# A change to a kernel

A Trainium2 kernel in raw Bass. Each change is traced through the code before it is run; then its result is given, and at the end why.

## The inputs

The reference program's inputs, by name, type and shape:

~~~text
x: float32 [32, 128, 128]
cond_1024: float32 [32, 128]
fside_Bx1x1024x16_0: float32 [32, 1, 128, 16]
itok_B_14_1018: int32 [32]
L0_cond_W_f: float32 [128, 128]
L0_cond_b_f: float32 [128]
L0_cond_W_i: float32 [128, 128]
L0_cond_b_i: float32 [128]
L0_cond_W_h: float32 [128, 128]
L0_cond_b_h: float32 [128]
L1_cond_W_router: float32 [8, 256]
L1_cond_router_bias: float32 [8]
L1_cond_s_w1: float32 [2, 256, 128]
L1_cond_s_w3: float32 [2, 256, 128]
L1_cond_s_w2: float32 [2, 128, 256]
L1_cond_r_w1: float32 [8, 128, 128]
L1_cond_r_w2: float32 [8, 128, 128]
L2_cond_W: float32 [128, 128]
L2_cond_fc_bias: float32 [128]
~~~

## The kernel

This version passes the check below. Parts that the changes do not touch are left out, as marked.

~~~python
import concourse.bass as bass
from concourse import mybir
from contextlib import ExitStack
B, S, D = 32, 128, 128
R = 16
E = 8
SHARED = 2
GB = 4
N = GB * S
GROUPS = B // GB
PAD = S + 1
EPS = 1e-8
# ... lines 13 to 20 left out
class Step:
    def __init__(self, start, register=None, step=2):
        self.start, self.register, self.step = start, register, step
    def plus(self, n):
        return Step(self.start + n, self.register, self.step)
    @property
    def runs(self):
        return self.register is not None or 0 <= self.start < GROUPS
    @property
    def first(self):
        return self.register is None and self.start == 0
    @property
    def parity(self):
        return self.start % 2
    def count(self, per_group, k):
        if self.register is None:
            return self.start * per_group + k
        return self.register * (self.step * per_group) + (self.start * per_group + k)
def build(nc, xT, condT, fsT, fsR, itok, wfT, bf, wiT, bi, whT, bh, wrT, rbias, s1T, s3T, s2T, r1T, r2T, wlT, fcb,
# ... lines 40 to 42 left out
    with ExitStack() as ctx:
        def sb(name, shape, dt=F32):
            return ctx.enter_context(nc.sbuf_tensor(name, shape, dt))
        def sem(name):
            return ctx.enter_context(nc.semaphore(name))
# ... lines 48 to 59 left out
        block_mask = sb("block_mask", [128, N])
# ... lines 61 to 64 left out
        eps_col = sb("eps_col", [128, 1])
        ones = sb("ones", [128, 128])
        scan_mask = sb("scan_mask", [128, GB * PAD])
        tok_i = sb("tok_i", [128, B], I32)
        tok_f = sb("tok_f", [128, B])
        keep = sb("keep", [128, B])
        all_zero = sb("all_zero", [128, B])
        hit_a = sb("hit_a", [128, B])
        hit_b = sb("hit_b", [128, B])
# ... lines 74 to 80 stand in the diff
        inp = sb("inp", [128, N])
        cand = sb("cand", [128, N])
        gate_sum = sb("gate_sum", [128, N])
        log_sum = sb("log_sum", [128, N])
        inv_sum = sb("inv_sum", [128, N])
        forget_norm = sb("forget_norm", [128, N])
        input_norm = sb("input_norm", [128, N])
        new_info = sb("new_info", [128, N])
        log_ret = sb("log_ret", [128, GB * PAD])
        log_cum = sb("log_cum", [128, GB * PAD])
        log_scale = sb("log_scale", [128, N])
        scaling = sb("scaling", [128, N])
        retained = sb("retained", [128, N])
        scaled = sb("scaled", [128, GB * PAD])
        scaled_cum = sb("scaled_cum", [128, GB * PAD])
        hidden = sb("hidden", [128, N])
        x1 = [sb(f"x1_{p}", [128, N]) for p in range(2)]
        x1_hi = [sb(f"x1_hi{p}", [128, N], F32R) for p in range(2)]
        x1_lo = [sb(f"x1_lo{p}", [128, N], F32R) for p in range(2)]
# ... lines 100 to 108 left out
        gates_T = sb("gates_T", [128, N], F32R)
        silu = [sb(f"silu{p}", [128, N]) for p in range(2)]
        h_shared = sb("h_shared", [128, SU, N])
        gelu = [sb(f"gelu{p}", [128, N]) for p in range(3)]
        h_gated = [sb(f"h_gated{p}", [128, N]) for p in range(3)]
        x2 = sb("x2", [128, N])
        x2_hi = sb("x2_hi", [128, N], F32R)
        x2_lo = sb("x2_lo", [128, N], F32R)
        v_in = sb("v_in", [128, GB * R])
        v_parts = sb("v_parts", [128, 2, GB * R], F32R)
        u_in = sb("u_in", [128, 128])
        z1 = sb("z1", [128, N])
        act2 = sb("act2", [128, N])
        x3 = sb("x3", [128, N])
# ... lines 123 to 133 stand in the diff
        setup_step, cond_routed, route_cond_ready = sem("setup_step"), sem("cond_routed"), sem("route_cond_ready")
        x_hi_ready, x_lo_ready, gates_mm = sem("x_hi_ready"), sem("x_lo_ready"), sem("gates_mm")
        forget_ready, inp_ready, cand_ready = sem("forget_ready"), sem("inp_ready"), sem("cand_ready")
        gate_sum_ready, log_sum_ready, inv_sum_ready = sem("gate_sum_ready"), sem("log_sum_ready"), sem("inv_sum_ready")
        forget_norm_ready, input_norm_ready = sem("forget_norm_ready"), sem("input_norm_ready")
        new_info_ready, log_ret_ready, log_cum_ready = sem("new_info_ready"), sem("log_ret_ready"), sem("log_cum_ready")
        log_scale_ready, scaling_ready, retained_ready = sem("log_scale_ready"), sem("scaling_ready"), sem("retained_ready")
        scaled_ready, scaled_cum_ready, hidden_ready = sem("scaled_ready"), sem("scaled_cum_ready"), sem("hidden_ready")
        x1_ready, x1_hi_ready, x1_lo_ready = sem("x1_ready"), sem("x1_hi_ready"), sem("x1_lo_ready")
        route_mm, logits_ready, score_ready = sem("route_mm"), sem("logits_ready"), sem("score_ready")
        gate_step, gate_parts_ready = sem("gate_step"), sem("gate_parts_ready")
        gates_T_mm, gates_T_ready = sem("gates_T_mm"), sem("gates_T_ready")
        shared_mm, silu_ready, h_shared_ready = sem("shared_mm"), sem("silu_ready"), sem("h_shared_ready")
        expert_mm, gate_mm, gelu_ready = sem("expert_mm"), sem("gate_mm"), sem("gelu_ready")
        h_gated_ready, down_mm = sem("h_gated_ready"), sem("down_mm")
        x2_ready, x2_hi_ready, x2_lo_ready = sem("x2_ready"), sem("x2_hi_ready"), sem("x2_lo_ready")
        v_hi_ready, v_lo_ready = sem("v_hi_ready"), sem("v_lo_ready")
        z1_mm, z1_ready, linear_mm, act2_ready = sem("z1_mm"), sem("z1_ready"), sem("linear_mm"), sem("act2_ready")
        x3_ready, out_ready = sem("x3_ready"), sem("out_ready")
        block = ctx.enter_context(nc.Block())
        GATE_STEPS = 24
        SETUP_STEPS = 11
        SMALL = 10
        TURNS = (GROUPS - 4) // 2
        def columns(g, width):
            return bass.ds(g.count(width, 0), width)
        def column(g, per_group, j):
            return bass.ds(g.count(per_group, j), 1)
# ... lines 162 to 170 stand in the diff
                    for half in range(2):
# ... lines 172 to 181 stand in the diff
            sp.dma_start(w_raw[:, WL, :], wlT).then_inc(wup_loaded, 16)
            sp.dma_start(v_in[:], fsT[:, 0:GB * R]).then_inc(v_loaded, 16)
            for half in range(2):
# ... lines 185 to 190 stand in the diff
                step(Step(2, turn))
            step(Step(GROUPS - 3))
            step(Step(GROUPS - 2))
            step(Step(GROUPS - 1))
            sp.wait_ge(out_ready, GROUPS)
            sp.dma_start(outT[:, (GROUPS - 1) * N:GROUPS * N], out_sb[:]).then_inc(out_stored, 16)
            sp.wait_ge(out_stored, 16 * (GROUPS + 1))
        @block.scalar
        def _(act):
# ... lines 200 to 212 left out
            def gates(g):
                if g.first:
                    act.wait_ge(small_loaded, 16 * SMALL)
                act.wait_ge(gates_mm, g.count(3, 1))
                nc.scalar.activation(forget[:], bank[0][:], ACT.Sigmoid, bias=biases[:, 0:1]).then_inc(forget_ready, 1)
                act.wait_ge(gates_mm, g.count(3, 2))
                if not g.first:
                    act.wait_ge(input_norm_ready, g.count(1, 0))
                nc.scalar.activation(inp[:], bank[1][:], ACT.Sigmoid, bias=biases[:, 1:2]).then_inc(inp_ready, 1)
                act.wait_ge(gates_mm, g.count(3, 3))
# ... lines 223 to 245 stand in the diff
                nc.scalar.activation(score[:], logits[:], ACT.Sigmoid).then_inc(score_ready, 1)
            def shared(g):
                nc.scalar.preload_act_table_set("silu_and_others")
                for s in range(SU):
                    act.wait_ge(shared_mm, g.count(SU, s + 1))
# ... lines 251 to 258 stand in the diff
                    elif e == 0 and not g.first:
                        act.wait_ge(h_gated_ready, g.count(E, 0))
                    nc.scalar.activation(gelu[e % 3][:], bank[e % 3][:], ACT.Gelu).then_inc(gelu_ready, 1)
            def linear(g):
                if g.runs:
                    if g.first:
                        act.wait_ge(setup_step, SETUP_STEPS)
                    act.wait_ge(linear_mm, g.count(1, 1))
                    if not g.first:
                        act.wait_ge(x3_ready, g.count(1, 0))
                    for j in range(GB):
                        last = nc.scalar.activation(act2[:, j * S:(j + 1) * S], LINEAR[:, j * S:(j + 1) * S], ACT.Gelu,
# ... lines 271 to 289 stand in the diff
                step(Step(2, turn))
            step(Step(GROUPS - 3))
            step(Step(GROUPS - 2))
            step(Step(GROUPS - 1))
            linear(Step(GROUPS - 1))
        @block.gpsimd
        def _(pool):
            nc.gpsimd.memset(ones[:], 1.0).then_inc(consts_ready, 1)
# ... lines 298 to 313 stand in the diff
                    pool.wait_ge(pads_ready, 4)
                nc.gpsimd.tensor_tensor(scaled[:].rearrange("p (b s) -> p b s", b=GB)[:, :, 1:PAD],
# ... lines 316 to 323 stand in the diff
            def output(g):
                if g.runs:
                    pool.wait_ge(act2_ready, g.count(1, 1))
                    pool.wait_ge(x2_ready, g.count(1, 1))
                    nc.gpsimd.tensor_tensor(x3[:], x2[:], act2[:], ALU.add).then_inc(x3_ready, 1)
                    pool.wait_ge(x3_ready, g.count(1, 1))
                    pool.wait_ge(out_stored, g.count(16, 16))
                    if g.first:
                        pool.wait_ge(setup_step, SETUP_STEPS)
                    nc.gpsimd.tensor_tensor(out_sb[:].rearrange("p (b s) -> p b s", b=GB),
                                            x3[:].rearrange("p (b s) -> p b s", b=GB),
# ... lines 335 to 352 stand in the diff
                step(Step(2, turn))
            step(Step(GROUPS - 3))
            step(Step(GROUPS - 2))
            step(Step(GROUPS - 1))
            output(Step(GROUPS - 1))
# ... lines 358 to 368 stand in the diff
                dve.wait_ge(forget_ready, g.count(1, 1))
# ... lines 370 to 378 stand in the diff
                if not g.first:
                    dve.wait_ge(retained_ready, g.count(1, 0))
                nc.vector.tensor_tensor_scan(log_cum[:], scan_mask[:], log_ret[:], 0.0, ALU.mult, ALU.add)\
                    .then_inc(log_cum_ready, 1)
                dve.wait_ge(log_cum_ready, g.count(1, 1))
                nc.vector.tensor_tensor(seq(log_scale), seq(log_cum)[:, :, S:PAD].to_broadcast([128, GB, S]),
                                        seq(log_cum)[:, :, 0:S], ALU.subtract).then_inc(log_scale_ready, 1)
            def recurrence(g):
                dve.wait_ge(scaled_ready, g.count(1, 1))
                nc.vector.tensor_tensor_scan(scaled_cum[:], scan_mask[:], scaled[:], 0.0, ALU.mult, ALU.add)\
                    .then_inc(scaled_cum_ready, 1)
                dve.wait_ge(scaled_cum_ready, g.count(1, 1))
                dve.wait_ge(retained_ready, g.count(1, 1))
                if not g.first:
                    dve.wait_ge(x1_ready, g.count(1, 0))
                for j in range(GB):
                    last = nc.vector.scalar_tensor_tensor(
                        hidden[:, j * S:(j + 1) * S], retained[:, j * S:(j + 1) * S], cond[:, column(g, GB, j)],
                        scaled_cum[:, j * PAD + 1:(j + 1) * PAD], ALU.mult, ALU.add)
                last.then_inc(hidden_ready, 1)
            def split_x1(g):
                dve.wait_ge(x1_ready, g.count(1, 1))
                nc.vector.tensor_copy(x1_hi[g.parity][:], x1[g.parity][:]).then_inc(x1_hi_ready, 1)
            def route_logits(g):
                dve.wait_ge(route_mm, g.count(1, 1))
                if g.first:
                    dve.wait_ge(route_cond_ready, 1)
                nc.vector.tensor_tensor(logits[:], ROUTE[:, 0:GB * E], route_cond[:, columns(g, GB * E)], ALU.add)\
# ... lines 407 to 420 left out
            def choose(g, link, a, src):
# ... lines 422 to 424 left out
                link(nc.vector.tensor_reduce(t1["first" + a][:], t8["ranked" + a][:], AX.X, ALU.max))
                link(tt(t8["one" + a][:], t8["ranked" + a][:], wide(t1["first" + a]), ALU.is_equal))
            def choose_first(g):
                link = gate_link(g, 1)
                dve.wait_ge(score_ready, g.count(1, 1))
                if not g.first:
                    dve.wait_ge(gates_T_mm, g.count(1, 0))
                link(tt(t8["biased"][:], sc, per_expert(route_bias), ALU.add))
                choose(g, link, "1", "biased")
            def choose_second(g):
                link = gate_link(g, 7)
                link(nc.vector.scalar_tensor_tensor(t8["rest"][:], t8["one1"][:], -BIG, t8["biased"][:],
                                                    ALU.mult, ALU.add))
                choose(g, link, "2", "rest")
            def gates_of_chosen(g):
                link = gate_link(g, 13)
                link(tt(t8["chosen"][:], t8["one1"][:], t8["one2"][:], ALU.add))
                link(tt(t8["kept"][:], t8["chosen"][:], sc, ALU.mult))
                link(nc.vector.tensor_reduce(t1["denom"][:], t8["kept"][:], AX.X, ALU.add))
                link(nc.vector.tensor_scalar(t1["denom_eps"][:], t1["denom"][:], 1e-9, None, ALU.add))
                link(nc.vector.reciprocal(t1["inv_denom"][:], t1["denom_eps"][:]))
                link(nc.vector.tensor_scalar(t1["valid"][:], t1["denom"][:], 1e-9, None, ALU.is_gt))
                link(tt(t1["gain_valid"][:], t1["inv_denom"][:], t1["valid"][:], ALU.mult))
                link(nc.vector.tensor_scalar(t1["fallback"][:], t1["valid"][:], -0.5, 0.5, ALU.mult, ALU.add))
                link(tt(t8["gate_a"][:], t8["kept"][:], wide(t1["gain_valid"]), ALU.mult))
                link(tt(t8["even"][:], t8["chosen"][:], wide(t1["fallback"]), ALU.mult))
                link(tt(t8["gate"][:], t8["gate_a"][:], t8["even"][:], ALU.add))
                link(nc.vector.tensor_copy(gate_parts[:, :, 0:E], t8["gate"][:]))
                tt(gate_parts[:, :, E:2 * E], t8["gate"][:], gate_parts[:, :, 0:E].bitcast(F32), ALU.subtract)\
                    .then_inc(gate_parts_ready, 1)
            def gates_out(g):
                dve.wait_ge(gates_T_mm, g.count(1, 1))
                if not g.first:
                    dve.wait_ge(gate_mm, g.plus(-1).count(E, E))
                nc.vector.tensor_copy(gates_T[:], ROUTE[:]).then_inc(gates_T_ready, 1)
            def shared(g, s):
                dve.wait_ge(silu_ready, g.count(SU, s + 1))
                if s == 0 and not g.first:
                    dve.wait_ge(down_mm, g.plus(-1).count(E, E))
                nc.vector.scalar_tensor_tensor(h_shared[:, s, :], silu[s % 2][:], 1.0 / SHARED,
                                               PAIRS[s][1][:], ALU.mult, ALU.mult)\
                    .then_inc(h_shared_ready, 1)
            def expert(g, e):
                dve.wait_ge(gelu_ready, g.count(E, e + 1))
# ... lines 469 to 471 left out
                nc.vector.tensor_tensor(h_gated[e % 3][:], gelu[e % 3][:], GATE[e % 2][:], ALU.mult)\
                    .then_inc(h_gated_ready, 1)
            def residual2(g):
                dve.wait_ge(down_mm, g.count(E, E))
                if not g.first:
                    dve.wait_ge(x3_ready, g.count(1, 0))
                nc.vector.scalar_tensor_tensor(x2[:], ACC[:], 1.0 / 4, x1[g.parity][:], ALU.mult, ALU.add)\
# ... lines 479 to 482 left out
                nc.vector.tensor_tensor(x2_lo[:], x2[:], x2_hi[:].bitcast(F32), ALU.subtract).then_inc(x2_lo_ready, 1)
            def split_v(g):
                dve.wait_ge(v_loaded, g.count(16, 16))
                if not g.first:
# ... lines 487 to 489 left out
                nc.vector.tensor_tensor(v_parts[:, 1, :], v_in[:], v_parts[:, 0, :].bitcast(F32), ALU.subtract)\
                    .then_inc(v_lo_ready, 1)
            def mask_z1(g):
                if g.runs:
                    dve.wait_ge(z1_mm, g.count(1, 1))
                    nc.vector.tensor_tensor(z1[:], block_mask[:], LOWRANK[:], ALU.mult).then_inc(z1_ready, 1)
# ... lines 496 to 500 left out
            nc.vector.memset(eps_col[:], EPS).then_inc(pads_ready, 1)
            nc.vector.memset(log_ret[:], 0.0).then_inc(pads_ready, 1)
            nc.vector.memset(scaled[:], 0.0).then_inc(pads_ready, 1)
            link(nc.vector.memset(scan_mask[:], 1.0))
            nc.vector.memset(seq(scan_mask)[:, :, 0:1], 0.0).then_inc(pads_ready, 1)
            dve.wait_ge(w0_loaded, 48)
            nc.vector.tensor_copy(w_hi[:, 0:W1, :], w_raw[:, 0:W1, :]).then_inc(w0_split, 1)
            split_x(Step(0))
            dve.wait_ge(w0_split, 1)
            nc.vector.tensor_tensor(w_lo[:, 0:W1, :], w_raw[:, 0:W1, :], w_hi[:, 0:W1, :].bitcast(F32), ALU.subtract)\
                .then_inc(w0_split, 1)
            dve.wait_ge(small_loaded, 16 * SMALL)
            nc.vector.tensor_scalar(keep[:], cond[:], KEEP, None, ALU.is_lt).then_inc(keep_ready, 1)
            link(nc.vector.tensor_copy(tok_f[:], tok_i[:]))
            link(nc.vector.tensor_scalar(hit_a[:], tok_f[:], index[:, 0:1], None, ALU.is_equal))
            link(nc.vector.tensor_scalar(hit_b[:], tok_f[:], index[:, 1:2], None, ALU.is_equal))
            link(nc.vector.tensor_tensor(hit_a[:], hit_a[:], hit_b[:], ALU.add))
            link(nc.vector.tensor_scalar(bias2[:], cond[:], biases[:, 3:4], None, ALU.add))
# ... lines 519 to 524 stand in the diff
                nc.vector.tensor_copy(w_hi[:, a:b, :], w_raw[:, a:b, :]).then_inc(wup_split, 1)
                dve.wait_ge(wup_split, 1 if a == W1 else 3)
                nc.vector.tensor_tensor(w_lo[:, a:b, :], w_raw[:, a:b, :], w_hi[:, a:b, :].bitcast(F32), ALU.subtract)\
# ... lines 528 to 533 stand in the diff
            link(nc.vector.tensor_tensor(hit_b[:], all_zero[:], hit_a[:], ALU.mult))
            dve.wait_ge(cond_routed, 1)
            nc.vector.tensor_copy(route_cond[:], bank[7][:, 0:B * E]).then_inc(route_cond_ready, 1)
            nc.vector.tensor_tensor(gain[:], hit_b[:], keep[:], ALU.max).then_inc(keep_ready, 1)
            dve.wait_ge(keep_ready, 2)
            dve.wait_ge(route_cond_ready, 1)
            link(nc.vector.tensor_scalar(gain[:], gain[:], 1.0, None, ALU.add))
            assert setup[0] == SETUP_STEPS
            dve.wait_ge(consts_loaded, 48)
            dve.wait_ge(consts_ready, 1)
            nc.vector.tensor_copy(eye[:], eye_raw[:]).then_inc(consts_ready, 1)
# ... lines 545 to 578 stand in the diff
                step(Step(1, turn))
                step(Step(2, turn))
            step(Step(GROUPS - 3))
            step(Step(GROUPS - 2))
            step(Step(GROUPS - 1))
            split_v(Step(GROUPS - 1))
            mask_z1(Step(GROUPS - 1))
        @block.tensor
        def _(pe):
            def split_product(out, w, hi, lo, start=True, stop=True):
                nc.tensor.matmul(out, w_hi[:, w, :], hi, start=start, stop=False)
                nc.tensor.matmul(out, w_lo[:, w, :], hi, start=False, stop=False)
                return nc.tensor.matmul(out, w_hi[:, w, :], lo, start=False, stop=stop)
# ... lines 592 to 601 stand in the diff
                    split_product(bank[n][:], n, x_hi[:], x_lo[:]).then_inc(gates_mm, 1)
            def route(g):
                pe.wait_ge(x1_hi_ready, g.count(1, 1))
                pe.wait_ge(x1_lo_ready, g.count(1, 1))
                if g.first:
                    pe.wait_ge(route_cond_ready, 1)
                else:
                    pe.wait_ge(gates_T_ready, g.count(1, 0))
                for j in range(GB):
                    out = ROUTE[:, j * E:(j + 1) * E]
                    hi, lo = (t[g.parity][:, j * S:(j + 1) * S] for t in (x1_hi, x1_lo))
                    nc.tensor.matmul(out, hi, wr_hi[:], start=True, stop=False)
                    nc.tensor.matmul(out, hi, wr_lo[:], start=False, stop=False)
                    last = nc.tensor.matmul(out, lo, wr_hi[:], start=False, stop=True)
                last.then_inc(route_mm, 1)
            def shared(g):
                if g.first:
                    pe.wait_ge(wup_split, 4)
                for s in range(SU):
                    if s == 0 and not g.first:
                        pe.wait_ge(h_gated_ready, g.count(E, 0))
# ... lines 623 to 630 stand in the diff
                        pe.wait_ge(silu_ready, g.count(SU, 1))
                    hi, lo = x1_hi[g.parity][:], x1_lo[g.parity][:]
                    split_product(PAIRS[s][0][:], W1 + s, hi, lo)
                    split_product(PAIRS[s][1][:], W3 + s, hi, lo).then_inc(shared_mm, 1)
            def transpose_gates(g):
                pe.wait_ge(gate_parts_ready, g.count(1, 1))
                if g.first:
                    pe.wait_ge(consts_ready, 4)
                for j in range(GB):
                    last = nc.tensor.matmul(ROUTE[:, j * S:(j + 1) * S], gate_parts[:, j, :], eye[:],
                                            start=True, stop=True)
                last.then_inc(gates_T_mm, 1)
            def low_rank(g):
                if g.runs:
                    pe.wait_ge(x2_lo_ready, g.count(1, 1))
                    pe.wait_ge(v_lo_ready, g.count(1, 1))
                    if g.plus(1).runs:
                        pe.wait_ge(silu_ready, g.plus(1).count(SU, 2))
# ... lines 649 to 651 left out
            def linear(g):
                if g.runs:
                    if g.plus(1).runs:
                        pe.wait_ge(h_shared_ready, g.plus(1).count(SU, 1))
                    split_product(LINEAR[:], WL, x2_hi[:], x2_lo[:], stop=False)
                    pe.wait_ge(z1_ready, g.count(1, 1))
                    pe.wait_ge(u_loaded, g.count(32, 32))
                    nc.tensor.matmul(LINEAR[:], u_in[:], z1[:], start=False, stop=True).then_inc(linear_mm, 1)
            def up(g, e):
                if e < 3:
                    if e == 0:
                        pe.wait_ge(h_shared_ready, g.count(SU, SU))
                else:
                    pe.wait_ge(gelu_ready, g.count(E, e - 2))
                split_product(bank[e % 3][:], WR + e, x1_hi[g.parity][:], x1_lo[g.parity][:]).then_inc(expert_mm, 1)
            def spread_gate(g, e):
# ... lines 668 to 674 stand in the diff
            def shared_down(g):
                if g.first:
                    pe.wait_ge(down_loaded, 32)
                else:
                    pe.wait_ge(x2_ready, g.count(1, 0))
                pe.wait_ge(h_shared_ready, g.count(SU, SU))
                for s in range(SU):
                    nc.tensor.matmul(ACC[:], down[:, s, :], h_shared[:, s, :], start=(s == 0), stop=False)
            def expert_down(g, e):
                pe.wait_ge(h_gated_ready, g.count(E, e + 1))
# ... lines 685 to 702 stand in the diff
                    if e + 2 < E:
                        up(g, e + 2)
                    if e + 1 < E:
                        spread_gate(g, e + 1)
                    expert_down(g, e)
            gates(Step(0))
            pe.wait_ge(keep_ready, 1)
            pe.wait_ge(consts_ready, 1)
            nc.tensor.matmul(bank[6][:, 0:B], ones[:], keep[:], start=True, stop=True).then_inc(kept_counted, 1)
            for b in range(B):
# ... lines 713 to 718 stand in the diff
                step(Step(2, turn))
            step(Step(GROUPS - 3))
            step(Step(GROUPS - 2))
            step(Step(GROUPS - 1))
            low_rank(Step(GROUPS - 1))
            linear(Step(GROUPS - 1))
_OUT = (D, B * S)
def kernel(x, cond_1024, fside_Bx1x1024x16_0, itok_B_14_1018, L0_cond_W_f, L0_cond_b_f, L0_cond_W_i, L0_cond_b_i,
# ... lines 727 to 739 left out
    block_mask = np.where(sequence[:, None] == np.arange(N)[None, :] // S, f(1.0 / (D * R)), f(0)).astype(f)
# ... lines 741 to 744 left out
    arrays = {
        "xT": lay(np.asarray(x).reshape(B * S, D), 1, 0),
# ... lines 747 to 775 left out
~~~

## The check

Each version is built for the chip and then run in the instruction-level simulator with its race detector on. The run must end, and the outputs must be finite and agree with the reference within bounds. A version can fail by a data race, a semaphore race, a deadlock, NaN or inf, wrong values, a read of memory that it has not written, or a refusal by the build. The simulator fills memory that was never written with NaN and refuses most reads of bytes that still belong to an earlier tile. The race detector takes semaphore waits and drains, with what follows from them, as order. Queue order serves between TensorE's matmuls and transposes, except in the row-tile case below; on another engine it does not order a compute instruction's write after an earlier compute instruction's read, whatever the distance. It also counts as data races, when nothing orders them, two engines on one PSUM bank and 32-partition quadrant, reads included; two matmuls from different row tiles of one tiling mode into one bank and quadrant; and two Pool instructions in which different Q7 cores both read or both write the same 16 partitions, the cores being counted from each operand's start partition. A wait on an engine's compute instruction covers its earlier compute instructions. Most reads of SBUF or PSUM bytes last written under another tensor's name are refused, padding included.

## Change 1, to the kernel above

~~~diff
--- before.py
+++ after.py
@@ -74,7 +74,8 @@
         gain = sb("gain", [128, B])
         bias2 = sb("bias2", [128, B])
         route_cond = sb("route_cond", [128, B * E])
-        x_in = [sb(f"x_in{p}", [128, N]) for p in range(2)]
+        x_in = sb("x_in", [128, N])
+        x_res = sb("x_res", [128, N])
         x_hi = sb("x_hi", [128, N], F32R)
         x_lo = sb("x_lo", [128, N], F32R)
         forget = sb("forget", [128, N])
@@ -123,11 +124,11 @@
         out_sb = sb("out_sb", [128, N])
         bank = [ctx.enter_context(nc.psum_tensor(f"bank{i}", [128, N], F32)) for i in range(8)]
         ACC, ROUTE, LOWRANK, LINEAR = bank[5], bank[6], bank[7], bank[4]
-        GATE = (bank[3], bank[4])
+        GATE = (bank[3], bank[7])
         PAIRS = ((bank[3], bank[4]), (bank[7], bank[5]), (bank[0], bank[1]), (bank[2], bank[3]))
         w0_loaded, wup_loaded, down_loaded = sem("w0_loaded"), sem("wup_loaded"), sem("down_loaded")
         small_loaded, consts_loaded = sem("small_loaded"), sem("consts_loaded")
-        x_loaded = [sem(f"x_loaded{p}") for p in range(2)]
+        x_loaded, x_res_loaded = sem("x_loaded"), sem("x_res_loaded")
         v_loaded, u_loaded, out_stored = sem("v_loaded"), sem("u_loaded"), sem("out_stored")
         w0_split, wup_split, consts_ready = sem("w0_split"), sem("wup_split"), sem("consts_ready")
         pads_ready, keep_ready, kept_counted = sem("pads_ready"), sem("keep_ready"), sem("kept_counted")
@@ -162,9 +163,12 @@
         @block.sync
         def _(sp):
             def step(g):
+                if g.plus(3).runs:
+                    sp.wait_ge(x_lo_ready, g.plus(2).count(1, 1))
+                    sp.dma_start(x_in[:], xT[:, columns(g.plus(3), N)]).then_inc(x_loaded, 16)
                 if g.plus(2).runs:
-                    sp.wait_ge(x1_ready, g.count(1, 1))
-                    sp.dma_start(x_in[g.parity][:], xT[:, columns(g.plus(2), N)]).then_inc(x_loaded[g.parity], 16)
+                    sp.wait_ge(x1_ready, g.plus(1).count(1, 1))
+                    sp.dma_start(x_res[:], xT[:, columns(g.plus(2), N)]).then_inc(x_res_loaded, 16)
                 if not g.first:
                     sp.wait_ge(out_ready, g.count(1, 0))
                     sp.dma_start(v_in[:], fsT[:, columns(g, GB * R)]).then_inc(v_loaded, 16)
@@ -172,10 +176,10 @@
                         sp.dma_start(u_in[64 * half:64 * half + 64, :],
                                      fsR[columns(g, GB * R), :]).then_inc(u_loaded, 16)
                     sp.dma_start(outT[:, columns(g.plus(-1), N)], out_sb[:]).then_inc(out_stored, 16)
-            sp.dma_start(x_in[0][:], xT[:, 0:N]).then_inc(x_loaded[0], 16)
+            sp.dma_start(x_in[:], xT[:, 0:N]).then_inc(x_loaded, 16)
             for n, w in enumerate((wfT, wiT, whT)):
                 sp.dma_start(w_raw[:, n, :], w).then_inc(w0_loaded, 16)
-            sp.dma_start(x_in[1][:], xT[:, N:2 * N]).then_inc(x_loaded[1], 16)
+            sp.dma_start(x_res[:], xT[:, 0:N]).then_inc(x_res_loaded, 16)
             sp.dma_start(w_raw[:, W1:W3, :], s1T).then_inc(wup_loaded, 16)
             sp.dma_start(w_raw[:, W3:WR, :], s3T).then_inc(wup_loaded, 16)
             sp.dma_start(w_raw[:, WR:WL, :], r1T).then_inc(wup_loaded, 16)
@@ -185,6 +189,12 @@
                 sp.dma_start(u_in[64 * half:64 * half + 64, :], fsR[0:GB * R, :]).then_inc(u_loaded, 16)
             sp.dma_start(down[:, 0:SU, :], s2T).then_inc(down_loaded, 16)
             sp.dma_start(down[:, SU:SU + E, :], r2T).then_inc(down_loaded, 16)
+            sp.wait_ge(x_lo_ready, 1)
+            sp.dma_start(x_in[:], xT[:, N:2 * N]).then_inc(x_loaded, 16)
+            sp.wait_ge(x1_ready, 1)
+            sp.dma_start(x_res[:], xT[:, N:2 * N]).then_inc(x_res_loaded, 16)
+            sp.wait_ge(x_lo_ready, 2)
+            sp.dma_start(x_in[:], xT[:, 2 * N:3 * N]).then_inc(x_loaded, 16)
             step(Step(0))
             with sp.Fori(0, TURNS) as turn:
                 step(Step(1, turn))
@@ -223,23 +233,26 @@
                 if not g.first:
                     act.wait_ge(new_info_ready, g.count(1, 0))
                 nc.scalar.activation(cand[:], bank[2][:], ACT.Identity, bias=biases[:, 2:3]).then_inc(cand_ready, 1)
-            def logs(g):
+            def logs(g, before):
                 nc.scalar.preload_act_table_set("natural_log_exp_and_others")
-                act.wait_ge(gate_sum_ready, g.count(1, 1))
-                nc.scalar.activation(log_sum[:], gate_sum[:], ACT.Ln).then_inc(log_sum_ready, 1)
-                act.wait_ge(log_sum_ready, g.count(1, 1))
-                nc.scalar.activation(inv_sum[:], log_sum[:], ACT.Exp, scale=-1.0).then_inc(inv_sum_ready, 1)
-                act.wait_ge(forget_norm_ready, g.count(1, 1))
-                if g.first:
-                    act.wait_ge(pads_ready, 4)
-                nc.scalar.activation(log_ret[:].rearrange("p (b s) -> p b s", b=GB)[:, :, 1:PAD],
-                                     forget_norm[:].rearrange("p (b s) -> p b s", b=GB),
-                                     ACT.Ln, bias=eps_col[:, 0:1]).then_inc(log_ret_ready, 1)
-                act.wait_ge(log_scale_ready, g.count(1, 1))
-                nc.scalar.activation(scaling[:], log_scale[:], ACT.Exp).then_inc(scaling_ready, 1)
-                nc.scalar.activation(retained[:].rearrange("p (b s) -> p b s", b=GB),
-                                     log_cum[:].rearrange("p (b s) -> p b s", b=GB)[:, :, 1:PAD],
-                                     ACT.Exp).then_inc(retained_ready, 1)
+                if g.runs:
+                    act.wait_ge(gate_sum_ready, g.count(1, 1))
+                    nc.scalar.activation(log_sum[:], gate_sum[:], ACT.Ln).then_inc(log_sum_ready, 1)
+                    act.wait_ge(log_sum_ready, g.count(1, 1))
+                    nc.scalar.activation(inv_sum[:], log_sum[:], ACT.Exp, scale=-1.0).then_inc(inv_sum_ready, 1)
+                if before.runs:
+                    act.wait_ge(log_scale_ready, before.count(1, 1))
+                    nc.scalar.activation(scaling[:], log_scale[:], ACT.Exp).then_inc(scaling_ready, 1)
+                    nc.scalar.activation(retained[:].rearrange("p (b s) -> p b s", b=GB),
+                                         log_cum[:].rearrange("p (b s) -> p b s", b=GB)[:, :, 1:PAD],
+                                         ACT.Exp).then_inc(retained_ready, 1)
+                if g.runs:
+                    act.wait_ge(forget_norm_ready, g.count(1, 1))
+                    if g.first:
+                        act.wait_ge(pads_ready, 4)
+                    nc.scalar.activation(log_ret[:].rearrange("p (b s) -> p b s", b=GB)[:, :, 1:PAD],
+                                         forget_norm[:].rearrange("p (b s) -> p b s", b=GB),
+                                         ACT.Ln, bias=eps_col[:, 0:1]).then_inc(log_ret_ready, 1)
             def scores(g):
                 nc.scalar.preload_act_table_set("sigmoid_and_others")
                 act.wait_ge(logits_ready, g.count(1, 1))
@@ -251,8 +264,10 @@
                     if s >= 2 or not g.first:
                         act.wait_ge(h_shared_ready, g.count(SU, s - 1))
                     nc.scalar.activation(silu[s % 2][:], PAIRS[s][0][:], ACT.Silu).then_inc(silu_ready, 1)
-            def experts(g):
+            def experts(g, prev):
                 for e in range(E):
+                    if e == 3:
+                        linear(prev)
                     act.wait_ge(expert_mm, g.count(E, e + 1))
                     if e >= 3:
                         act.wait_ge(h_gated_ready, g.count(E, e - 2))
@@ -271,19 +286,21 @@
                                                     bias=bias2[:, column(g, GB, j)])
                     last.then_inc(act2_ready, 1)
             def step(g):
-                nxt, prev = g.plus(1), g.plus(-1)
                 scores(g)
-                if nxt.runs:
-                    gates(nxt)
+                if g.plus(2).runs:
+                    gates(g.plus(2))
                 shared(g)
-                if nxt.runs:
-                    logs(nxt)
+                if g.plus(1).runs:
+                    logs(g.plus(2), g.plus(1))
                 nc.scalar.preload_act_table_set("gelu_and_others")
-                if not g.first:
-                    linear(prev)
-                experts(g)
+                experts(g, g.plus(-1))
+            nc.scalar.preload_act_table_set("sigmoid_and_others")
             gates(Step(0))
-            logs(Step(0))
+            logs(Step(0), Step(-1))
+            logs(Step(-1), Step(0))
+            nc.scalar.preload_act_table_set("sigmoid_and_others")
+            gates(Step(1))
+            logs(Step(1), Step(-1))
             step(Step(0))
             with act.Fori(0, TURNS) as turn:
                 step(Step(1, turn))
@@ -298,16 +315,19 @@
             nc.gpsimd.memset(out_sb[:], 0.0).then_inc(out_stored, 16)
             def split_x(g):
                 pool.wait_ge(x_hi_ready, g.count(1, 1))
-                nc.gpsimd.tensor_tensor(x_lo[:], x_in[g.parity][:], x_hi[:].bitcast(F32), ALU.subtract)\
+                nc.gpsimd.tensor_tensor(x_lo[:], x_in[:], x_hi[:].bitcast(F32), ALU.subtract)\
                     .then_inc(x_lo_ready, 1)
-            def norms(g):
+            def input_norms(g):
                 pool.wait_ge(inv_sum_ready, g.count(1, 1))
                 pool.wait_ge(inp_ready, g.count(1, 1))
                 nc.gpsimd.tensor_tensor(input_norm[:], inp[:], inv_sum[:], ALU.mult).then_inc(input_norm_ready, 1)
+            def new_infos(g):
                 pool.wait_ge(input_norm_ready, g.count(1, 1))
                 pool.wait_ge(cand_ready, g.count(1, 1))
+                if not g.first:
+                    pool.wait_ge(scaled_ready, g.count(1, 0))
                 nc.gpsimd.tensor_tensor(new_info[:], input_norm[:], cand[:], ALU.mult).then_inc(new_info_ready, 1)
-            def tail(g):
+            def scale(g):
                 pool.wait_ge(scaling_ready, g.count(1, 1))
                 pool.wait_ge(new_info_ready, g.count(1, 1))
                 if g.first:
@@ -316,8 +336,10 @@
                                         scaling[:].rearrange("p (b s) -> p b s", b=GB),
                                         new_info[:].rearrange("p (b s) -> p b s", b=GB), ALU.mult)\
                     .then_inc(scaled_ready, 1)
+            def residual1(g):
                 pool.wait_ge(hidden_ready, g.count(1, 1))
-                nc.gpsimd.tensor_tensor(x1[g.parity][:], hidden[:], x_in[g.parity][:], ALU.add).then_inc(x1_ready, 1)
+                pool.wait_ge(x_res_loaded, g.count(16, 16))
+                nc.gpsimd.tensor_tensor(x1[g.parity][:], hidden[:], x_res[:], ALU.add).then_inc(x1_ready, 1)
                 pool.wait_ge(x1_hi_ready, g.count(1, 1))
                 nc.gpsimd.tensor_tensor(x1_lo[g.parity][:], x1[g.parity][:], x1_hi[g.parity][:].bitcast(F32),
                                         ALU.subtract).then_inc(x1_lo_ready, 1)
@@ -335,18 +357,28 @@
                                             gain[:, columns(g, GB)].unsqueeze(2).to_broadcast([128, GB, S]),
                                             ALU.mult).then_inc(out_ready, 1)
             def step(g):
-                nxt, prev = g.plus(1), g.plus(-1)
+                nxt, after_next = g.plus(1), g.plus(2)
+                if after_next.runs:
+                    input_norms(after_next)
                 if nxt.runs:
-                    norms(nxt)
-                    tail(nxt)
-                if g.plus(2).runs:
-                    split_x(g.plus(2))
-                if not g.first:
-                    output(prev)
+                    scale(nxt)
+                if after_next.runs:
+                    new_infos(after_next)
+                if nxt.runs:
+                    residual1(nxt)
+                if g.plus(3).runs:
+                    split_x(g.plus(3))
+                if not g.first:
+                    output(g.plus(-1))
             split_x(Step(0))
-            norms(Step(0))
-            tail(Step(0))
+            input_norms(Step(0))
+            new_infos(Step(0))
+            scale(Step(0))
             split_x(Step(1))
+            residual1(Step(0))
+            input_norms(Step(1))
+            new_infos(Step(1))
+            split_x(Step(2))
             step(Step(0))
             with pool.Fori(0, TURNS) as turn:
                 step(Step(1, turn))
@@ -358,11 +390,10 @@
         @block.vector
         def _(dve):
             def split_x(g):
-                dve.wait_ge(x_loaded[g.parity], 16 * (g.start // 2 + 1) if g.register is None
-                            else g.register * 16 + 16 * (g.start // 2 + 1))
+                dve.wait_ge(x_loaded, g.count(16, 16))
                 if not g.first:
                     dve.wait_ge(gates_mm, g.plus(-1).count(3, 3))
-                nc.vector.tensor_copy(x_hi[:], x_in[g.parity][:]).then_inc(x_hi_ready, 1)
+                nc.vector.tensor_copy(x_hi[:], x_in[:]).then_inc(x_hi_ready, 1)
             def seq(t):
                 return t[:].rearrange("p (b s) -> p b s", b=GB)
             def gate_total(g):
@@ -370,9 +401,10 @@
                 dve.wait_ge(inp_ready, g.count(1, 1))
                 nc.vector.scalar_tensor_tensor(gate_sum[:], forget[:], EPS, inp[:], ALU.add, ALU.add)\
                     .then_inc(gate_sum_ready, 1)
-            def retention(g):
+            def normalize(g):
                 dve.wait_ge(inv_sum_ready, g.count(1, 1))
                 nc.vector.tensor_tensor(forget_norm[:], forget[:], inv_sum[:], ALU.mult).then_inc(forget_norm_ready, 1)
+            def retention(g):
                 dve.wait_ge(log_ret_ready, g.count(1, 1))
                 if g.first:
                     dve.wait_ge(pads_ready, 4)
@@ -519,6 +551,7 @@
             link(nc.vector.tensor_copy(wr_hi[:], wr_raw[:, 0, :]))
             link(nc.vector.tensor_tensor(wr_lo[:], wr_raw[:, 0, :], wr_hi[:].bitcast(F32), ALU.subtract))
             gate_total(Step(0))
+            normalize(Step(0))
             retention(Step(0))
             dve.wait_ge(wup_loaded, 64)
             for a, b in ((W1, WR), (WR, BLOCKS)):
@@ -528,6 +561,7 @@
                     .then_inc(wup_split, 1)
                 if a == W1:
                     recurrence(Step(0))
+                    split_x(Step(1))
                     split_x1(Step(0))
             dve.wait_ge(kept_counted, 1)
             link(nc.vector.tensor_scalar(all_zero[:], bank[6][:, 0:B], 0.0, None, ALU.is_equal))
@@ -545,34 +579,39 @@
             nc.vector.tensor_copy(sel[:], sel_raw[:]).then_inc(consts_ready, 1)
             nc.vector.memset(gate_parts[:].bitcast(F32), 0.0).then_inc(consts_ready, 1)
             dve.wait_ge(consts_ready, 4)
-            split_x(Step(1))
+            gate_total(Step(1))
+            normalize(Step(1))
+            retention(Step(1))
+            split_x(Step(2))
             def step(g):
-                nxt, prev = g.plus(1), g.plus(-1)
+                nxt, after_next, prev = g.plus(1), g.plus(2), g.plus(-1)
                 route_logits(g)
                 if not g.first:
                     split_v(prev)
-                if nxt.runs:
-                    gate_total(nxt)
+                if after_next.runs:
+                    gate_total(after_next)
                 choose_first(g)
+                shared(g, 0)
                 choose_second(g)
-                shared(g, 0)
                 shared(g, 1)
-                gates_of_chosen(g)
                 shared(g, 2)
                 shared(g, 3)
+                if after_next.runs:
+                    normalize(after_next)
+                gates_of_chosen(g)
                 gates_out(g)
                 if not g.first:
                     mask_z1(prev)
-                if nxt.runs:
-                    retention(nxt)
+                if after_next.runs:
+                    retention(after_next)
                 for e in range(E):
                     expert(g, e)
                     if e == 1 and nxt.runs:
                         recurrence(nxt)
                     if e == 3 and nxt.runs:
                         split_x1(nxt)
-                    if e == 4 and g.plus(2).runs:
-                        split_x(g.plus(2))
+                    if e == 4 and g.plus(3).runs:
+                        split_x(g.plus(3))
                 residual2(g)
             step(Step(0))
             with dve.Fori(0, TURNS) as turn:
@@ -592,10 +631,10 @@
             def gates(g):
                 if g.first:
                     pe.wait_ge(w0_split, 2)
-                elif g.start == 1:
-                    pe.wait_ge(cand_ready, 1)
+                elif g.start <= 2:
+                    pe.wait_ge(cand_ready, g.start)
                 else:
-                    pe.wait_ge(gelu_ready, g.plus(-2).count(E, E))
+                    pe.wait_ge(gelu_ready, g.plus(-3).count(E, E))
                 pe.wait_ge(x_hi_ready, g.count(1, 1))
                 pe.wait_ge(x_lo_ready, g.count(1, 1))
                 for n in (WF, WI, WH):
@@ -623,8 +662,8 @@
                     elif s == 1 and not g.first:
                         pe.wait_ge(x2_ready, g.count(1, 0))
                     elif s == 2:
-                        if g.plus(1).runs:
-                            pe.wait_ge(cand_ready, g.plus(1).count(1, 1))
+                        if g.plus(2).runs:
+                            pe.wait_ge(cand_ready, g.plus(2).count(1, 1))
                         else:
                             pe.wait_ge(gelu_ready, g.count(E, 0))
                     elif s == 3:
@@ -668,7 +707,7 @@
                 if e == 0:
                     pe.wait_ge(gates_T_ready, g.count(1, 1))
                 if e == 1 and not g.first:
-                    pe.wait_ge(act2_ready, g.count(1, 0))
+                    pe.wait_ge(z1_ready, g.count(1, 0))
                 if e >= 2:
                     pe.wait_ge(h_gated_ready, g.count(E, e - 1))
                 nc.tensor.matmul(GATE[e % 2][:], sel[:, e, :], gates_T[:], start=True, stop=True).then_inc(gate_mm, 1)
@@ -685,18 +724,18 @@
                 nc.tensor.matmul(ACC[:], down[:, SU + e, :], h_gated[e % 3][:], start=False, stop=(e == E - 1))\
                     .then_inc(down_mm, 1)
             def step(g):
-                nxt, prev = g.plus(1), g.plus(-1)
+                prev = g.plus(-1)
                 route(g)
-                if nxt.runs:
-                    gates(nxt)
+                if g.plus(2).runs:
+                    gates(g.plus(2))
                 shared(g)
                 if not g.first:
                     low_rank(prev)
-                transpose_gates(g)
                 shared_down(g)
                 if not g.first:
                     linear(prev)
                 up(g, 0)
+                transpose_gates(g)
                 up(g, 1)
                 spread_gate(g, 0)
                 for e in range(E):
@@ -713,6 +752,7 @@
                 last = nc.tensor.matmul(bank[7][:, b * E:(b + 1) * E], cond[:, b:b + 1].to_broadcast([128, 128]),
                                         wr_raw[:, 1, :], start=True, stop=True)
             last.then_inc(cond_routed, 1)
+            gates(Step(1))
             step(Step(0))
             with pe.Fori(0, TURNS) as turn:
                 step(Step(1, turn))
~~~

### Trace

1. The diff in order.
 - `x_in` pair becomes `x_in` plus `x_res`, each [128, 512]; same bytes.
 - `GATE[1]` moves from bank 4 to bank 7. Semaphores become `x_loaded` and `x_res_loaded`.
 - SP: `x_in` is fetched three groups ahead after `x_lo_ready`, `x_res` two ahead after `x1_ready`; the preamble gains three loads.
 - ACT: `logs(g, before)` interleaves two groups; `linear(prev)` moves inside `experts` at e == 3; gates run two groups ahead.
 - Pool: `norms`/`tail` split into `input_norms`, `new_infos`, `scale`, `residual1`, reordered.
 - DVE: `split_x` uses one buffer; `normalize` leaves `retention`; work runs two groups ahead; `shared` and `gates_of_chosen` move.
 - PE: gates waits change; `spread_gate` e == 1 waits `z1_ready` instead of `act2_ready`; `transpose_gates(g)` moves after `linear(prev)` and `up(g, 0)`; `gates(Step(1))` is added.

2. Sizes: GROUPS = 8, TURNS = 2. Loop trips are groups 1, 2 and 3, 4; tail steps are 5, 6, 7. `Step(2, turn).plus(3)` at turn 1 is group 7, so no loop trip loads past the end. `Step(5).plus(3)` is 8 and does not run.

3. Can `x_in` be overwritten while read? Group 3 is loaded after `x_lo_ready` 3, so Pool has finished group 2, and Pool started after `x_hi_ready` 3. DVE waits `x_loaded` 64 for group 3, and the fourth DMA is the only one outstanding. The Trainium skill's "DMA: Bandwidth & Descriptors" warns that two DMAs in flight sharing one semaphore can fill each other's count; here each load follows consumption of the last. `x_res` group 2 follows `x1_ready` 2, and Pool waits `x_res_loaded` 48. Both close.

4. Does `x_hi` survive? Group 2's copy waits `gates_mm` 6, supplied by the added `gates(Step(1))`. `x_lo` follows `x_hi_ready` 3. PE `gates(Step(2))` waits `cand_ready` 2 plus both splits at 3. For group 3 it waits `gelu_ready` 8, the last read of the bank trio by group 0. Closed.

5. ACT `logs`. In the preamble, `logs(Step(-1), Step(0))` waits `log_scale_ready` 1, then writes `scaling` and `retained`; `logs(Step(1), Step(-1))` writes `log_ret` afterwards, so the group 0 scan is finished. In step 0, `scaling` of group 1 is written after `gates(Step(2))` waited `new_info_ready` 2, which follows Pool's `scale(Step(0))`. In step 6 there are no gates, so is `scaling` of group 7 ordered after Pool's `scale` of group 6? Step 5's `gelu` e = 5 waited `h_gated_ready` for e = 2, issued by DVE after `recurrence` of 6 waited `scaled_ready` 7. That closes it.

6. `forget`, `inv_sum`, `inp`: the next group's `forget` write follows ACT's own `forget_norm_ready` wait; `inv_sum` also follows `input_norm_ready`. `new_info` has the added `scaled_ready` wait. No open access here.

7. Bank 7 as `GATE[1]`: before it, `LOWRANK` is read by `mask_z1`, and the new `z1_ready` wait covers that. Its odd-e readers finish before `shared(g+1)` passes `h_gated_ready`. Bank 4 lost the `act2_ready` wait; ACT's `linear(prev)` precedes `gelu` e = 3, which feeds `h_gated_ready`, and the next group's first pair waits for all eight. The removed wait is replaced transitively.

8. Step 0 across engines. PE: `route`, gates 2, `shared`, `shared_down`, `up(0)`, `transpose_gates`, `up(1)`. No `linear(prev)` runs, since g.first. DVE reaches `gates_out` needing `gates_T_mm` 1. PE before the transpose needs `h_shared_ready` 4, which DVE supplies before `gates_out`. `up(g, 0)` waits for nothing later. Step 0 advances.

9. Does the moved transpose still precede what it feeds in step 1 (turn 0, prev = Step(0, turn))? PE now queues:
 `shared_down(g)`
 `linear(prev)`
 `up(g, 0)`
 `transpose_gates(g)`
 Inside `linear`, `split_product(LINEAR[:], WL, ...)` is followed by `pe.wait_ge(z1_ready, g.count(1, 1))`, which for group 0 demands `z1_ready` >= 1. The only printed increment is in `mask_z1`: `nc.vector.tensor_tensor(z1[:], block_mask[:], LOWRANK[:], ALU.mult).then_inc(z1_ready, 1)`.

10. Where is that on DVE? Step 1 has `gates_of_chosen(g)`, `gates_out(g)`, then `mask_z1(prev)`. `gates_out` opens with `dve.wait_ge(gates_T_mm, g.count(1, 1))`, which is 1 + 1 = 2 here. `gates_T_mm` is raised only by `last.then_inc(gates_T_mm, 1)` in `transpose_gates`, once per group, so it stands at 1 after step 0. PE cannot issue the second until `linear(prev)` has passed `z1_ready` 1.

11. Could anything break this? `mask_z1` is called only in step after `gates_out`, and once at the very end for group 7, so `z1_ready` is still 0. Neither queue skips a wait. Before the change `transpose_gates(g)` stood ahead of `shared_down` and `linear(prev)`, so DVE was released. Now PE needs DVE's `mask_z1` and DVE needs PE's transpose. The cycle holds on every schedule.

12. Remaining engines stop behind it: ACT waits for `expert_mm` of group 1 or, at e == 3, `linear_mm` 1, and SP in step 1 waits `x1_ready` 3, which needs DVE's later `recurrence`. None of them raises `z1_ready` or `gates_T_mm`.

13. Weighing: buffer rotation, the bank 7 move and the two-group lookahead close on printed waits, and step 0 showed no open access. The cross wait of steps 9 and 10 is certain in the first loop trip. The forecast is that the run stalls there, with PE on `z1_ready` >= 1 and DVE on `gates_T_mm` >= 2.

Verdict before the run: it deadlocks (chance of passing: 3 in 100).

### Result

The version deadlocked.

~~~text
DeadlockException: Deadlock detected!
simulate(): machine quiescent with 5 timeline(s) still parked — deadlock:
  Core 0: PE waits for DVE, DVE waits for PE.
  The program has branches, so an instruction said to be still to come may never run.
  Core 0: PE is stuck at I-2965 (FusedRegOps, just before kernel.py:698): z1_ready (Sem163) is 0 and must be >= 1. DVE I-1255 (TensorTensor, kernel.py:527) would add 1, but comes 2 instructions after I-1252, where DVE is stuck; 5 more instructions would add to it.
  Core 0: DVE is stuck at I-1252 (EventSemaphore, just before kernel.py:491): gates_T_mm (Sem147) is 1 and must be >= 2. PE I-2254 (Matmult, kernel.py:679) would add 1, but comes 8 instructions after I-2965, where PE is stuck; 4 more instructions would add to it.
  Core 0: PL is stuck at I-2943 (FusedRegOps, just before kernel.py:342): hidden_ready (Sem138) is 2 and must be >= 3. DVE I-1297 (TensorScalarPtr, kernel.py:427) would add 1, but comes 21 instructions after I-1252, where DVE is stuck; 3 more instructions would add to it.
  Core 0: ACT is stuck at I-352 (RegisterAlu, just before kernel.py:276): expert_mm (Sem152) is 8 and must be >= 9. PE I-2249 (Matmult, kernel.py:630) would add 1, but comes 4 instructions after I-2965, where PE is stuck; 39 more instructions would add to it.
  Core 0: SP is stuck at I-2923 (FusedRegOps, just before kernel.py:171): x1_ready (Sem139) is 2 and must be >= 3. PL I-768 (TensorTensor, kernel.py:342) would add 1, but comes 1 instruction after I-2943, where PL is stuck; 3 more instructions would add to it.
~~~

## Trying a fix

Steps 9 to 11 hold: in group 1, PE at `z1_ready` (0, needs 1) and DVE at `gates_T_mm` (1, needs 2) block each other. PL, ACT and SP wait behind them. Issuing `mask_z1(prev)` before `gates_out(g)` breaks the cycle and keeps the later transpose.

~~~diff
--- before.py
+++ after.py
@@ -600,7 +600,7 @@
                     normalize(after_next)
                 gates_of_chosen(g)
+                if not g.first:
+                    mask_z1(prev)
                 gates_out(g)
-                if not g.first:
-                    mask_z1(prev)
                 if after_next.runs:
                     retention(after_next)
~~~

`mask_z1(prev)` needs only `z1_mm`, which `low_rank(prev)` raises before PE reaches `linear(prev)`. DVE has then supplied all of `h_shared_ready`, so PE passes to the transpose. `z1` stays safe, since `low_rank` follows the preceding group's `linear` in PE order. No count or allocation changes. The risk is a fault first exposed in the loop or tail; the traced rotations of `x_in`, `scaling` and bank 7 appear closed. Chance of passing: 87 in 100.

The patched version passed the check.

The run passes: both waits resolve in all trips, and no race appears behind them. It does not show a chip's behaviour, as the patched version was not run on one. The patch cures the cycle and keeps the PE move. The forecast's claim that `low_rank(prev)` raises `z1_mm` rests on left-out lines. If it does, the new DVE order adds no wait on PE that `gates_out(g)` did not already have, because `low_rank(prev)` stands ahead of `transpose_gates(g)` on PE. Putting `transpose_gates(g)` ahead of `linear(prev)` would also break this cycle, but that version was not run.

## Why change 1 failed

The deciding rule comes from the code: an engine passes its waits in program order, so two increments that each lie behind the other engine's wait never come. In the original kernel PE issued the transpose before `linear(prev)`, so the same DVE order was harmless. A chip would hang too: the Trainium skill's "Debugging Trainium Hangs" lists unsatisfiable semaphore waits as a cause. No chip run is shown.

The trace in hindsight. Steps 9 and 10 decided it, and step 11 closed the cycle. Step 12 offers a stop for ACT "at e == 3, `linear_mm` 1". That is unreachable: `up(g, 0)` stands behind `linear(prev)`, so ACT stops at e == 0 with `expert_mm` 8 and 9 needed. The step also leaves out Pool, which waits `hidden_ready` >= 3 at 2. SP's `x1_ready` 3 is confirmed. The access checks in steps 3 to 7 recount correctly; the deadlocked run covers them only as far as it got in step 1, and the patched version, which differs only in DVE order, supports them further.

To carry over. When a block on one engine is moved behind a wait on another engine, list that other engine's queue up to the awaited increment and check that no wait there needs the moved block, directly or through a third engine. Check every trip in which both waits run; here the first is the first one with work of a previous group.
